# A change to a kernel

A Trainium2 kernel in Tile. Each change is traced through the code before it is run; then its result is given, and at the end why.

## The inputs

From the reference program:

~~~python
kernel_name = 'mk_decoder_preln_d1_seqx_r4_e81e9e'
~~~

The reference program's inputs, by name, type and shape:

~~~text
x: float32 [16, 256, 256]
ctx_1024: float32 [16, 256, 256]
L0_attn_W_qkv: float32 [16, 256, 48]
L0_attn_W_out: float32 [16, 16, 256]
L0_xattn_ifgate_w: float32 [16, 768]
L0_xattn_ifgate_b: float32 [16]
L0_xattn_outnorm_w: float32 [256]
L0_ffn_router_w: float32 [256, 8]
L0_ffn_router_b: float32 [8]
L0_ffn_expert_up: float32 [8, 1024, 256]
L0_ffn_expert_down: float32 [8, 256, 1024]
~~~

## The kernel

This version passes the check below. Parts that the changes do not touch are left out, as marked.

~~~python
import math
from contextlib import ExitStack
import numpy as np
import concourse.bass as bass
import concourse.tile as tile
from concourse import mybir
from concourse.bass_utils import run_bass_kernel_spmd
from concourse.masks import make_identity
from concourse._compat import with_exitstack
F32 = mybir.dt.float32
I32 = mybir.dt.int32
SP, PE, ACT = mybir.EngineType.SP, mybir.EngineType.PE, mybir.EngineType.Activation
AF = mybir.ActivationFunctionType
ALU = mybir.AluOpType
AX = mybir.AxisListType
PSUM = bass.MemoryType.PSUM
P = 128
B, S, D = 16, 256, 256
NA, HA = 16, 16
NQ = NA // 4
NX, HX = 8, 32
E, FF = 8, 1024
SC = S // P
DC = D // P
FC = FF // P
GB = 8
UB = 4
TB = 256
HP = 32
PB = 3
UT = UB * SC
EARLY = 2
SUB = TB // P
REGION = B * S
TOKENS = B * S
ROW = D + E + 1
def halves(u):
    return (2 * u * UB * S - E * (P - 1)) // P + 1
HALF = [halves(1)]
PAIR = [(halves(2) - HALF[0] - E) // 2]
# ... lines 41 to 43 left out
FIRST = HALF[0]
SECOND = FIRST + PAIR[0]
THIRD = SECOND + PAIR[1]
NBLK = THIRD + PAIR[2] + HALF[1]
GAP = 12
UPS = 3
SPARE = 3
AHEAD = 4
CAP = 15.0
LN_EPS = 1e-5
NORM_EPS = 1e-6
BACKEND_EPS = 5e-5
# ... lines 56 to 71 left out
):
    nc = tc.nc
    const = ctx.enter_context(tc.tile_pool(name="const", bufs=1))
    xpool = ctx.enter_context(tc.tile_pool(name="x", bufs=1))
    dram = ctx.enter_context(tc.tile_pool(name="dram", bufs=1, space=bass.MemoryType.DRAM))
    nc.scalar.preload_act_table_set("natural_log_exp_and_others")
    xs = []
    for g in range(B // GB):
        xg = xpool.tile([P, GB, SC, ROW], F32, tag=f"x{g}", name=f"x{g}")
        xs.append(xg)
    def load(b):
        nc.sync.dma_start(out=xs[b // GB][:, b % GB, :, :D], in_=x[b].rearrange("(c p) d -> p c d", p=P))
    def xtile(b, c):
        return xs[b // GB][:, b % GB, c, :D]
    ident = const.tile([P, P], F32, name="ident")
    make_identity(nc, ident)
    ones = const.tile([P, P], F32, name="ones")
    nc.gpsimd.memset(ones, 1.0)
    later = const.tile([P, P], F32, name="later")
# ... lines 91 to 94 left out
    follows = const.tile([P, E, UT], F32, name="follows")
    nc.vector.memset(follows, 1.0)
    nc.vector.memset(follows[:, :, 0], 0.0)
    mask_a = const.tile([P, SC, P], F32, name="mask_a")
# ... lines 99 to 103 left out
    gain = const.tile([P, D], F32, name="gain")
    wrout_sb = const.tile([P, DC, HP], F32, name="wrout_sb")
    nc.vector.memset(wrout_sb, 0.0)
    brout_sb = const.tile([P, E], F32, name="brout_sb")
    def counted(shape, pattern, base, by_partition, name):
        i = const.tile([P, NBLK], I32, tag="counted", name=f"{name}_i")[:, : math.prod(shape[1:])]
        if len(shape) == 3:
            i = i.rearrange("p (a b) -> p a b", a=shape[1])
        nc.gpsimd.iota(i, pattern=pattern, base=base, channel_multiplier=by_partition)
        f = const.tile(shape, F32, name=name)
        nc.gpsimd.tensor_copy(f, i)
        return f
# ... lines 116 to 125 left out
    table = dram.tile([E * REGION + TB, ROW], F32, tag="table", name="table")
    acc = out.rearrange("b s d -> (b s) d")
    free = const.tile([P, E], F32, name="free")
    nc.vector.tensor_copy(free, regions)
    given = const.tile([P, E], F32, name="given")
    turn = const.tile([P, E], F32, name="turn")
    nc.vector.memset(given, 0.0)
    def statistics(b, mv, rstd):
        for c in range(SC):
            st = lstm.tile([P, 6], F32, tag="st", name="st", bufs=4)
            nc.vector.bn_stats(st, xtile(b, c))
            nc.vector.bn_aggr(mv[:, c, :], st)
        nc.vector.tensor_scalar(rstd, mv[:, :, 1], LN_EPS, None, ALU.add)
        nc.scalar.activation(rstd, rstd, AF.Ln)
        nc.scalar.activation(rstd, rstd, AF.Exp, scale=-0.5)
    def normalized(xn, b, mv, rstd, engine=nc.gpsimd):
        for c in range(SC):
            engine.tensor_scalar(
                xn[:, c, :], xtile(b, c), mv[:, c, 0:1], rstd[:, c : c + 1], ALU.subtract, ALU.mult
            )
    def transposed(pool, src):
        ps = pool.tile([P, DC, S], F32, tag="t", name="ps_t")
        for dc in range(DC):
            for c in range(SC):
                nc.tensor.transpose(ps[:, dc, c * P : (c + 1) * P], src(c, dc), ident)
        return ps
    mixers = ExitStack()
    lstm = mixers.enter_context(tc.tile_pool(name="lstm", bufs=2))
    ps_t = ctx.enter_context(tc.tile_pool(name="ps_t", bufs=2, space=PSUM))
    attention = ExitStack()
    ps_p = attention.enter_context(tc.tile_pool(name="ps_p", bufs=3, space=PSUM))
    singles = []
    def bank(shape, name):
        if singles:
            return singles[0].tile(shape, F32, tag="s", name=name)
        ps = ps_p.tile([P, 2, 512], F32, tag="s", name=name)[:, 0, : math.prod(shape[1:])]
        if len(shape) == 3:
            return ps.rearrange("p (a b) -> p a b", a=shape[1])
        if len(shape) == 4:
            return ps.rearrange("p (a b c) -> p a b c", a=shape[1], b=shape[2])
        return ps
    def four(name):
        if singles:
            tiles = [singles[0].tile([P, 3 * P], F32, tag="s", name=name) for _ in range(4)]
            return tiles, [(slice(h, h + 1), t[:, None, :]) for h, t in enumerate(tiles)]
        pairs_ = [ps_p.tile([P, 2, 512], F32, tag="s", name=name)[:, :, : 3 * P] for _ in range(2)]
        return [p[:, h, :] for p in pairs_ for h in range(2)], [
            (slice(2 * j, 2 * j + 2), p) for j, p in enumerate(pairs_)
        ]
    att = attention.enter_context(tc.tile_pool(name="att", bufs=2, side="right"))
    big = attention.enter_context(tc.tile_pool(name="big", bufs=1, side="right"))
    extra = const.tile([P, 1], F32, name="extra")
    nc.vector.tensor_reduce(extra, ident.rearrange("p (g h) -> p g h", h=HP)[:, :, HA], AX.X, ALU.add)
    ks = []
    for i in range(2):
        kt = big.tile([P, NQ, S], F32, tag=f"kt{i}", name=f"kt{i}")
        nc.vector.tensor_copy(kt.rearrange("p q s -> p (q s)"), extra.to_broadcast([P, NQ * S]))
        ks.append(kt)
    wqk_in = lstm.tile([P, DC, 2 * NA * HA], F32, tag="mb", name="wqk_in")
    wv_sb = big.tile([P, DC, NA * HA], F32, tag="wv_sb", name="wv_sb")
    wout_sb = lstm.tile([P, 2, D], F32, tag="xn", name="wout_sb", bufs=3)
# ... lines 187 to 196 left out
    wqk_sb = big.tile([P, DC, NA, 2, HA], F32, tag="wqk_sb", name="wqk_sb")
    for dc in range(DC):
        (nc.scalar.copy if dc == 0 else nc.vector.tensor_copy)(
            wqk_sb[:, dc].rearrange("p n j h -> p j n h"),
            wqk_in[:, dc].rearrange("p (j n h) -> p j n h", j=2, h=HA),
        )
    vs, mxs = [], []
    for i in range(2):
        v = big.tile([P, SC, NA, HP], F32, tag=f"v{i}", name=f"v{i}")
# ... lines 206 to 208 left out
    for i in range(2):
        m = big.tile([P, SC, HP], F32, tag=f"mxs{i}", name=f"mxs{i}")
        nc.gpsimd.memset(m, 0.0)
        mxs.append(m)
    wq = const.tile([P, SC, NA], F32, name="wq")
    def output_sums():
        ps = ps_t.tile([P, D], F32, tag="t", name="ps_wsum")
        for c in range(2):
            nc.tensor.matmul(ps, lhsT=ones, rhs=wout_sb[:, c, :], start=c == 0, stop=c == 1)
        own = const.tile([P, P // NA], F32, name="own")
        nc.vector.tensor_reduce(own, ident.rearrange("p (i l) -> p i l", l=NA), AX.X, ALU.add)
        for c in range(SC):
            wsel = big.tile([P, NA, P // NA], F32, tag="wsel", name="wsel")
# ... lines 222 to 225 left out
            nc.vector.tensor_reduce(wq[:, c, :], wsel, AX.X, ALU.add)
    def step(f, *args):
        return lambda: f(*args)
    seq, quads = {}, {}
    pace = [None]
    def start1(b):
        mv = lstm.tile([P, SC, 2], F32, tag="mv1", name="mv1")
        rstd = lstm.tile([P, SC], F32, tag="rstd1", name="rstd1")
        statistics(b, mv, rstd)
        xn = lstm.tile([P, SC, D], F32, tag="xn", name="xn", bufs=3)
        normalized(xn, b, mv, rstd, nc.gpsimd if b else nc.vector)
        seq[b] = {"xn": xn}
    def turn1(b):
        xn = seq[b]["xn"]
        ps = transposed(ps_t, lambda c, dc: xn[:, c, dc * P : (dc + 1) * P])
        xnt = att.tile([P, DC, S], F32, tag="xnt", name="xnt", bufs=1)
        nc.scalar.copy(xnt, ps)
        seq[b]["xnt"] = xnt
    def project(b, half):
        xnt = seq[b]["xnt"]
        if half == 0:
            seq[b]["qt"] = att.tile([P, NQ, S], F32, tag="qt", name="qt")
        ps = ps_t.tile([P, 2, S], F32, tag="t", name="ps_qk")
# ... lines 249 to 265 left out
    def project_v(b):
        xnt = seq[b]["xnt"]
        ps = ps_t.tile([P, SC, D], F32, tag="t", name="ps_v")
        for c in range(SC):
            for dc in range(DC):
                nc.tensor.matmul(
                    ps[:, c, :], lhsT=xnt[:, dc, c * P : (c + 1) * P], rhs=wv_sb[:, dc, :],
                    start=dc == 0, stop=dc == DC - 1,
                )
        nc.scalar.copy(vs[b % 2][:, :, :, :HA], ps.rearrange("p c (n h) -> p c n h", n=NA))
    def rows(h):
        return slice(HP * h, HP * h + HP)
    def diagonals(p):
        for block in (p[:, :, :P], p[:, :, S:]):
            i = nc.gpsimd.affine_select(
                out=block, in_=block, compare_op=ALU.is_ge, fill=0.0, base=0,
                pattern=[[0, 4], [1, P]], channel_multiplier=-1,
            )
        pace[0] = i.ins
    def maxima(k):
        b, quad = divmod(k, NQ)
        qt, kt, mx = seq[b]["qt"], ks[b % 2], mxs[k % 2]
        ps = [ps_p.tile([P, 2, 512], F32, tag="s", name="ps_s") for _ in range(2)]
        def channels(h):
            return slice(HP * h, HP * h + HA)
# ... lines 291 to 300 left out
        less = att.tile([P, 4, SC, P], F32, tag="less", name="less", bufs=1)
        off = att.tile([P, 4], F32, tag="off", name="off")
# ... lines 303 to 311 left out
        rowed = att.tile([P, SC, HP], F32, tag="rowed", name="rowed")
# ... lines 313 to 320 left out
    def weights(k):
        b, quad = divmod(k, NQ)
        kt, qt = ks[b % 2], seq[b]["qt"]
        p = att.tile([P, 4, 3 * P], F32, tag="p", name="p", bufs=PB)
# ... lines 325 to 337 left out
    def values(k):
        b, quad = divmod(k, NQ)
        p, v = quads[k]["p"], vs[b % 2]
        if quad == 0:
            seq[b]["avt"] = att.tile([P, NQ, S], F32, tag="avt", name="avt", bufs=1)
        pa = ps_t.tile([P, S], F32, tag="t", name="ps_av")
# ... lines 344 to 355 left out
    def by_token(b):
        avt = seq[b]["avt"]
        for c in range(SC):
            ps = ps_t.tile([P, NA, HP], F32, tag="t", name="ps_o")
# ... lines 360 to 364 left out
            rs = att.tile([P, NA], F32, tag="rs", name="rs")
# ... lines 366 to 372 left out
    def reorder(g):
        outs = {}
        def gather(c, h0):
            if h0 == 0:
                outs[c] = lstm.tile([P, P, HA], F32, tag="mb", name="o")
            ps = bank([P, P, 4], "ps_r")
            for h in range(4):
                nc.tensor.transpose(
                    ps[:, :, h], avs[g][:, c, h0 + h, :, :].rearrange("p b n -> p (b n)"), ident
                )
            nc.scalar.copy(outs[c][:, :, h0 : h0 + 4], ps)
        def spread(c, i0, sc):
            ps = bank([P, 4, GB, NA], "ps_x")
            for i in range(4):
                nc.tensor.transpose(
                    ps[:, i].rearrange("p b n -> p (b n)"),
                    outs[c][:, (i0 + i) * NA + sc * 8 :, :][:, :8, :].rearrange("p l h -> p (l h)"),
                    ident,
                )
            at = c * 8 + i0
            dst = xs[g][:, :, sc, :D].rearrange("p b (n i) -> p b n i", i=NA)[:, :, :, at : at + 4]
            nc.vector.tensor_tensor(dst, ps.rearrange("p i b n -> p b n i"), dst, ALU.add)
        gathers = [step(gather, c, h0) for c in range(SC) for h0 in range(0, HA, 4)]
        spreads = [step(spread, c, i0, sc) for c in range(SC) for i0 in (0, 4) for sc in range(SC)]
        return gathers, spreads
    wg = lstm.tile([P, 2 * DC, HP], F32, tag="wg", name="wg", bufs=1)
    nc.gpsimd.memset(wg, 0.0)
    wg_in = lstm.tile([P, 3 * DC, 2 * NX], F32, tag="wg_in", name="wg_in", bufs=1)
# ... lines 401 to 403 left out
    bg = lstm.tile([P, 1], F32, tag="bg", name="bg", bufs=1)
# ... lines 405 to 408 left out
    less_cap = lstm.tile([P, 1], F32, tag="less_cap", name="less_cap", bufs=1)
    nc.gpsimd.memset(less_cap, -CAP)
    sumcol = lstm.tile([P, HP], F32, tag="sumcol", name="sumcol", bufs=1)
# ... lines 412 to 414 left out
    def load2(b):
        cin = lstm.tile([P, SC, D], F32, tag="cin", name="cin", bufs=UB + 2)
        nc.sync.dma_start(out=cin, in_=cx[b].rearrange("(c p) d -> p c d", p=P))
        mix.setdefault(b, {})["cin"] = cin
    def quick(b):
        return nc.vector if b >= GB else nc.gpsimd
    def start2(b):
        mv = lstm.tile([P, SC, 2], F32, tag="mv2", name="mv2")
        rstd = lstm.tile([P, SC], F32, tag="rstd2", name="rstd2")
        statistics(b, mv, rstd)
        xn = lstm.tile([P, SC, D], F32, tag="xn", name="xn2", bufs=3)
        normalized(xn, b, mv, rstd, quick(b))
        mix.setdefault(b, {})["xn"] = xn
    def turn2(b):
        m = mix[b]
        m["qt"] = lstm.tile([P, DC, S], F32, tag="qt2", name="qt2", bufs=UB + 1)
        m["ct"] = lstm.tile([P, DC, S], F32, tag="ct2", name="ct2", bufs=UB + 1)
        ps = transposed(ps_t, lambda c, dc: m["cin"][:, c, dc * P : (dc + 1) * P])
        nc.vector.tensor_copy(m["ct"], ps)
        ps = transposed(ps_t, lambda c, dc: m["xn"][:, c, dc * P : (dc + 1) * P])
        nc.scalar.copy(m["qt"], ps)
    def gates(u):
        pg = ps_t.tile([P, S], F32, tag="t", name="ps_g")
        for k in range(2 * DC):
            for j in range(UB):
                m = mix[u * UB + j]
                nc.tensor.matmul(
                    pg[rows(j), :], lhsT=wg[:, k, :], rhs=m["qt" if k < DC else "ct"][:, k % DC, :],
                    start=k == 0, stop=k == 2 * DC - 1, tile_position=(0, HP * j), skip_group_check=True,
                )
        r = lstm.tile([P, 2, S], F32, tag="r", name="r", bufs=1)
# ... lines 446 to 451 left out
        cs = lstm.tile([P, S], F32, tag="cs", name="cs", bufs=1)
        nc.vector.tensor_tensor_scan(cs, ones[:, :1].to_broadcast([P, S]), nl, 0.0, ALU.mult, ALU.add)
        unit[u] = r, cs
    def gates_together(u):
        r, cs = unit[u]
        ps = ps_t.tile([P, S], F32, tag="t", name="ps_gt")[: P - NX]
        nc.tensor.matmul(ps, lhsT=ident[:, NX:], rhs=cs, start=True, stop=True)
        lf = r[:, 1, :]
        nc.scalar.copy(lf[: P - NX], ps)
        a = lstm.tile([P, S], F32, tag="a", name="a", bufs=1)
        nc.vector.scalar_tensor_tensor(a, r[:, 0, :], -2.0 * CAP, lf, ALU.mult, ALU.add)
        mm = lstm.tile([P, S], F32, tag="mm", name="mm", bufs=1)
        nc.vector.tensor_tensor_scan(mm, a, a, -3.0e38, ALU.max, ALU.max)
        nc.vector.tensor_tensor(cs, lf, mm, ALU.subtract)
        unit[u] = a, cs, mm
    def gates_out(u):
        a, cs, mm = unit[u]
        scratch = dram.tile([UB, NX, S], F32, tag=f"mm{u}", name=f"mm{u}")
        for j in range(UB):
            nc.sync.dma_start(out=scratch[j], in_=mm[HP * j : HP * j + NX, :])
        unit[u] = a, cs, scratch
    def gates_by_token(u):
        a, cs, scratch = unit[u]
        ps = ps_t.tile([P, 2, SC, P], F32, tag="t", name="ps_g2")
# ... lines 476 to 478 left out
        at = lstm.tile([P, SC, UB, NX], F32, tag="at", name="at")
        em = lstm.tile([P, SC, UB, NX], F32, tag="em", name="em")
        ps = ps.rearrange("p i c (j h) -> p i c j h", h=HP)[:, :, :, :, :NX]
        nc.vector.tensor_copy(at, ps[:, 0])
        nc.scalar.activation(em, ps[:, 1], AF.Exp, bias=less_cap[:, 0:1])
        nc.vector.tensor_scalar(em, em, BACKEND_EPS, None, ALU.add)
        unit[u] = at, em, scratch
    def maxima2(b):
        mb = lstm.tile([P, NX, S], F32, tag="mb", name="mb")
        nc.sync.dma_start(out=mb, in_=unit[b // UB][2][b % UB].partition_broadcast(P))
        mix[b]["mb"] = mb
        mix[b]["d"], mix[b]["ht"] = {}, {}
    def decay(b, dc):
        at, mb = unit[b // UB][0], mix[b]["mb"]
        d = lstm.tile([P, 4, 3 * P], F32, tag="d", name="d", bufs=PB)
        for h in range(4):
            n = 4 * dc + h
            j = b % UB
            nc.scalar.activation(d[:, h, :S], mb[:, n, :], AF.Exp, bias=at[:, 0, j, n : n + 1], scale=-1.0)
            nc.scalar.activation(d[:, h, S:], mb[:, n, P:], AF.Exp, bias=at[:, 1, j, n : n + 1], scale=-1.0)
        diagonals(d)
        mix[b]["d"][dc] = d
    def scores2(b, dc):
        m, d = mix[b], mix[b]["d"][dc]
        ps, parts_ = four("ps_sc")
# ... lines 504 to 516 left out
    def values2(b, dc):
        m = mix[b]
        cin, d = m["cin"], m["d"].pop(dc)
        m["ht"][dc] = lstm.tile([P, 2, S], F32, tag="ht", name="ht", bufs=3)
        ps = ps_t.tile([P, 2, S], F32, tag="t", name="ps_h")
        for i in range(2):
            for c in range(SC):
                for h in range(4):
                    n = 4 * dc + h
                    nc.tensor.matmul(
                        ps[rows(h), i, c * P :],
                        lhsT=cin[:, c, n * HX : (n + 1) * HX] if i == 0 else sumcol,
                        rhs=d[:, h, :S] if c == 0 else d[:, h, S:],
                        start=c == 0, stop=c == SC - 1, tile_position=(0, HP * h), skip_group_check=True,
                    )
        nc.scalar.copy(m["ht"][dc], ps)
    def finish(b):
        m, ht = mix[b], mix[b]["ht"]
        em = unit[b // UB][1]
        pd = ps_t.tile([P, SC, DC, P], F32, tag="t", name="ps_d")
        ps = ps_t.tile([P, SC, DC, P], F32, tag="t", name="ps_hn")
# ... lines 538 to 543 left out
        den = lstm.tile(shape, F32, tag="den", name="den")
# ... lines 545 to 551 left out
        sq = lstm.tile([P, SC * NX, HX], F32, tag="sq", name="sq", bufs=1)
        nc.scalar.activation(sq, flat, AF.Square)
        g = lstm.tile([P, SC * NX], F32, tag="g", name="g")
# ... lines 555 to 568 left out
    def layer3(b):
        u, j = divmod(b, UB)
        if j == 0:
            routed[u] = {
                "mv": lstm.tile([P, UT, 2], F32, tag="mv3", name="mv3"),
                "rstd": lstm.tile([P, UT], F32, tag="rstd3", name="rstd3"),
                "logit": lstm.tile([P, UT, E], F32, tag="logit", name="logit", bufs=1),
# ... lines 576 to 583 left out
    def scale3(b):
        u, j = divmod(b, UB)
        r = routed[u]
        for c in range(SC):
            i = SC * j + c
            quick(b).tensor_scalar(
                xtile(b, c), xtile(b, c), r["mv"][:, i, 0:1], r["rstd"][:, i : i + 1], ALU.subtract, ALU.mult
            )
    def turn3(b):
        ps = transposed(ps_t, lambda c, dc: xtile(b, c)[:, dc * P : (dc + 1) * P])
        xt = lstm.tile([P, DC, S], F32, tag="sq", name="xt3", bufs=1)
        nc.scalar.copy(xt, ps)
        routed[b // UB]["xt"] = xt
    def logits(b):
        u, j = divmod(b, UB)
        xt = routed[u]["xt"]
        if j == 0:
            routed[u]["rowed"] = lstm.tile([P, UB, P], F32, tag="r", name="rowed", bufs=1)
        ps = ps_t.tile([P, P], F32, tag="t", name="ps_l")
        for dc in range(DC):
            for c in range(SC):
                k = SC * dc + c
                nc.tensor.matmul(
                    ps[rows(k), :], lhsT=wrout_sb[:, dc, :], rhs=xt[:, dc, c * P : (c + 1) * P], start=True, stop=True,
                    tile_position=(0, HP * k), skip_group_check=True,
                )
        nc.scalar.copy(routed[u]["rowed"][:, j, :], ps)
    def logits_by_token(u):
        rowed, logit = routed[u]["rowed"], routed[u]["logit"]
        ps = ps_t.tile([P, UB, P], F32, tag="t", name="ps_lt")
        for j in range(UB):
            nc.tensor.transpose(ps[:, j, :], rowed[:, j, :], ident)
        logit = logit.rearrange("p (j c) e -> p j c e", c=SC)
        for dc in range(DC):
            part = ps.rearrange("p j (d c r) -> p d j c r", d=DC, c=SC)[:, dc, :, :, :E]
            other = logit if dc else brout_sb[:, None, None, :].to_broadcast([P, UB, SC, E])
            nc.vector.tensor_tensor(logit, part, other, ALU.add)
    def by_tile(t):
        return t[:, :, None].to_broadcast([P, UT, E])
    def by_expert(t):
        return t[:, None, :].to_broadcast([P, UT, E])
    def small(tag, shape=(P, UT, E), bufs=1):
        return lstm.tile(list(shape), F32, tag=tag, name=tag, bufs=bufs)
    def softmax3(u):
        logit = routed[u]["logit"]
        red = small("red", (P, UT))
        nc.vector.tensor_reduce(red, logit, AX.X, ALU.max)
        nc.vector.tensor_tensor(logit, logit, by_tile(red), ALU.subtract)
        nc.scalar.activation(logit, logit, AF.Exp)
    def choose(u):
        logit = routed[u]["logit"]
        red = small("red", (P, UT))
        nc.vector.tensor_reduce(red, logit, AX.X, ALU.add)
        nc.vector.reciprocal(red, red)
        prob = small("prob")
        nc.vector.tensor_tensor(prob, logit, by_tile(red), ALU.mult)
        chosen = lstm.tile([P, 2, UT, E], F32, tag="chosen", name="chosen", bufs=1)
        left = prob
        for k in range(2):
            red = small("red", (P, UT))
            nc.vector.tensor_reduce(red, left, AX.X, ALU.max)
            largest = small("largest")
            nc.vector.tensor_tensor(largest, left, by_tile(red), ALU.is_equal)
            nc.vector.tensor_tensor(largest, largest, by_expert(falling), ALU.mult)
            red = small("red", (P, UT))
            nc.vector.tensor_reduce(red, largest, AX.X, ALU.max)
            nc.vector.tensor_tensor(chosen[:, k], largest, by_tile(red), ALU.is_equal)
            if k == 0:
                left = small("left")
                nc.vector.scalar_tensor_tensor(left, chosen[:, 0], -2.0, prob, ALU.mult, ALU.add)
        by_e = small("sel", (P, E, UT))
        sel = by_e.rearrange("p e t -> p t e")
        nc.vector.tensor_tensor(sel, chosen[:, 0], chosen[:, 1], ALU.add)
        g, t0 = divmod(u * UT, GB * SC)
        weight = xs[g].rearrange("p b c r -> p (b c) r")[:, t0 : t0 + UT, D : D + E]
        nc.vector.tensor_tensor(weight, sel, prob, ALU.mult)
        sofar = small("sofar", (P, E, UT))
        nc.vector.tensor_tensor_scan(
            sofar.rearrange("p e t -> p (e t)"), follows.rearrange("p e t -> p (e t)"),
            by_e.rearrange("p e t -> p (e t)"), 0.0, ALU.mult, ALU.add,
        )
        routed[u].update(chosen=chosen, sel=by_e, sofar=sofar)
    def count(u):
        r = routed[u]
        ps = ps_t.tile([P, E * (UT + 1)], F32, tag="t", name="ps_n")
        before, total = ps[:, : E * UT], ps[:, E * UT :]
        nc.tensor.matmul(before, lhsT=ones, rhs=r["sofar"].rearrange("p e t -> p (e t)"), start=True, stop=False)
        nc.tensor.matmul(before, lhsT=later, rhs=r["sel"].rearrange("p e t -> p (e t)"), start=False, stop=True)
        nc.tensor.matmul(
            total, lhsT=ones, rhs=r["sofar"][:, :, UT - 1], start=True, stop=True, skip_group_check=True
        )
        before = before.rearrange("p (e t) -> p t e", t=UT)
        slot = small("slot")
        nc.vector.tensor_tensor(slot, before, by_expert(free), ALU.add)
        if u == 0:
            nc.tensor.matmul(
                ps[:, :E], lhsT=ones, rhs=r["sel"][:, :, 0], start=True, stop=True, skip_group_check=True
            )
            others = small("others", (P, E))
            nc.vector.tensor_tensor(turn, slot[:, 0, :], regions, ALU.subtract)
            nc.vector.tensor_tensor(others, numbers[:, 0, :], turn, ALU.subtract)
            nc.vector.tensor_tensor(turn, turn, ps[:, :E], ALU.subtract)
            nc.vector.scalar_tensor_tensor(turn, turn, float(P), others, ALU.add, ALU.subtract)
            nc.vector.tensor_tensor(turn, turn, r["sel"][:, :, 0], ALU.mult)
            nc.vector.tensor_tensor(turn, turn, others, ALU.add)
        nc.vector.tensor_tensor(free, free, total, ALU.add)
        mine = lstm.tile([P, 2, UT, E], F32, tag="mine", name="mine", bufs=1)
        nc.vector.tensor_tensor(mine, r["chosen"], slot[:, None].to_broadcast([P, 2, UT, E]), ALU.mult)
        placef = small("placef", (P, 2, UT))
        nc.vector.tensor_reduce(placef, mine, AX.X, ALU.add)
        place = lstm.tile([P, 2, UT], I32, tag="place", name="place")
        nc.vector.tensor_copy(place, placef)
        r["place"] = place
    def send(place, row):
        i = nc.gpsimd.indirect_dma_start(
            out=table, out_offset=bass.IndirectOffsetOnAxis(ap=place, axis=0), in_=row, in_offset=None,
            bounds_check=E * REGION - 1, oob_is_err=False,
        )
        if pace[0] is not None and not singles:
            tc.add_manual_dep(
                i.ins, pace[0].name, mybir.DependencyInfo(mybir.DependencyClass.Sync, mybir.DependencyReason.DATA),
                reason="rows go to the table one by one",
            )
        for other in sent:
            tc.declare_no_dep(i.ins, other, reason="the slots of any two rows differ")
        for other in fetched:
            tc.declare_no_dep(i.ins, other, reason="blocks given out before have no slot that was still free")
        sent.append(i.ins)
    def send_tile(u, i, k):
        g, t0 = divmod(u * UT, GB * SC)
        source = xs[g].rearrange("p b c r -> p (b c) r")
        send(routed[u]["place"][:, k, i : i + 1], source[:, t0 + i, :])
    plans, blk = {}, {}
    def plan(pool, ids, size, last=False):
        n, name = len(ids), f"p{ids[0]}"
        k = size // P
        def tile_(tag, shape, own=False):
            return pool.tile(list(shape), F32, tag=f"{tag}{name if own else ''}", name=tag, bufs=1)
        def count_over(have, cnt, nt):
            over = tile_("over", (P, E, TOKENS // P))[:, :, :nt]
            nc.vector.tensor_tensor(
                over, cnt[:, :, None].to_broadcast([P, E, nt]),
                thresholds[:, None, :nt].to_broadcast([P, E, nt]), ALU.is_gt,
            )
            nc.vector.tensor_reduce(have, over, AX.X, ALU.add)
        cnt, have = tile_("cnt", (P, E)), tile_("have", (P, E))
        nc.vector.tensor_tensor(cnt, free, regions, ALU.subtract)
        if not last:
            nc.vector.tensor_scalar(cnt, cnt, 0.5 - P, None, ALU.add)
        count_over(have, cnt, TOKENS // P)
        nc.vector.tensor_tensor(have, have, given, ALU.subtract)
        if k > 1:
            nc.vector.tensor_scalar(cnt, have, 0.5 - k, float(P) / k, ALU.add, ALU.mult)
            count_over(have, cnt, TOKENS // size)
        end, begin = tile_("end", (P, E)), tile_("begin", (P, E))
        nc.vector.tensor_tensor_scan(end, ones[:, :1].to_broadcast([P, E]), have, 0.0, ALU.mult, ALU.add)
        nc.vector.tensor_tensor(begin, end, have, ALU.subtract)
        shape = [P, n, E]
        one, tmp = tile_("one", shape, True), tile_("tmp", shape, True)
        at = blocks[:, :n, None].to_broadcast(shape)
        nc.vector.tensor_tensor(one, at, begin[:, None, :].to_broadcast(shape), ALU.is_ge)
        nc.vector.tensor_tensor(tmp, at, end[:, None, :].to_broadcast(shape), ALU.is_lt)
        nc.vector.tensor_tensor(one, one, tmp, ALU.mult)
        origin = tile_("origin", (P, E))
        nc.vector.scalar_tensor_tensor(origin, begin, -float(k), given, ALU.mult, ALU.add)
        nc.vector.scalar_tensor_tensor(origin, origin, float(P), regions, ALU.mult, ALU.add)
        which = tile_("which", (P, 2, n), True)
        nc.vector.tensor_tensor(tmp, one, falling[:, None, :].to_broadcast(shape), ALU.mult)
        nc.vector.tensor_reduce(which[:, 0, :], tmp, AX.X, ALU.add)
        nc.vector.tensor_tensor(tmp, one, origin[:, None, :].to_broadcast(shape), ALU.mult)
        nc.vector.tensor_reduce(which[:, 1, :], tmp, AX.X, ALU.add)
        nc.vector.scalar_tensor_tensor(which[:, 1, :], blocks[:, :n], float(size), which[:, 1, :], ALU.mult, ALU.add)
        if last:
            used = tile_("used", (P, n))
            nc.vector.tensor_reduce(used, one, AX.X, ALU.add)
            nc.vector.tensor_scalar(which[:, 1, :], which[:, 1, :], -float(E * REGION), None, ALU.add)
            nc.vector.tensor_tensor(which[:, 1, :], which[:, 1, :], used, ALU.mult)
            nc.vector.tensor_scalar(which[:, 1, :], which[:, 1, :], float(E * REGION), None, ALU.add)
        nc.vector.tensor_scalar(which[:, 0, :], which[:, 0, :], -1.0, float(E), ALU.mult, ALU.add)
        nc.vector.tensor_scalar(which[:, 0, :], which[:, 0, :], float(E - 1), None, ALU.min)
        whichi = pool.tile([P, 2, n], I32, tag=f"whichi{name}", name="whichi", bufs=1)
        nc.vector.tensor_copy(whichi, which)
        if not last:
            nc.vector.tensor_scalar(end, end, float(n), None, ALU.min)
            nc.vector.tensor_scalar(begin, begin, float(n), None, ALU.min)
            nc.vector.tensor_tensor(end, end, begin, ALU.subtract)
            nc.vector.scalar_tensor_tensor(given, end, float(k), given, ALU.mult, ALU.add)
        for i, b in enumerate(ids):
            plans[b] = one[:, i : i + 1, :], whichi[:1, :, i : i + 1], len(sent)
            blk[b] = {"n": k}
    def mixing(group, slow):
        b0, b1 = group * GB, (group + 1) * GB
        ready = b0 + UB
        u = b0 // UB
        def pause(n):
            return [None] * (n if slow else 0)
        first = [step(load2, b) for b in range(b0, ready)] + [step(start2, b0)]
        for b in range(b0, ready):
            if b + 1 < ready:
                first.append(step(start2, b + 1))
            first.append(step(turn2, b))
        first += [step(gates, u), None, None] + pause(4) + [step(gates_together, u), None]
        first += [step(gates_out, u), step(gates_by_token, u), None]
        first += [step(maxima2, b0)] + pause(2)
        units = [[(b, dc) for b in range(v * UB, (v + 1) * UB) for dc in range(DC)] for v in (u, u + 1)]
        gap = [(None, None)] * (GAP if slow else 0)
        halves = units[0] + gap + units[1]
        n, n0 = len(halves), len(units[0]) + len(gap)
        second = {
            0: [(load2, ready), (start2, ready)],
            1: [(load2, ready + 1), (turn2, ready), (start2, ready + 1)],
            2: [(turn2, ready + 1), (start2, ready + 2)],
            4: [(load2, ready + 2), (turn2, ready + 2), (start2, ready + 3)],
            5: [(load2, ready + 3)],
            6: [(turn2, ready + 3), (gates, u + 1)],
        }
        if slow:
            second = {
                0: [(load2, ready)],
                1: [(load2, ready + 1)],
                4: [(load2, ready + 2)],
                6: [(load2, ready + 3)],
                8: [(start2, ready)],
                9: [(turn2, ready), (start2, ready + 1)],
                10: [(turn2, ready + 1), (start2, ready + 2)],
                11: [(turn2, ready + 2), (start2, ready + 3)],
                12: [(turn2, ready + 3)],
                17: [(gates, u + 1)],
            }
        second[n0 - 1] = [(gates_out, u + 1), (gates_by_token, u + 1)]
        end = [(4, finish), (2, values2)] if slow else [(2, values2), (3, finish)]
        lags = ((1, scores2), *end, (5, layer3), (7, scale3), (8, turn3), (9, logits))
        sooner = ((1, scores2), *end, (4, layer3), (5, scale3), (6, turn3), (7, logits))
        rest, outgoing, part, v = [], [], 0, u
        for i in range(n + 16):
            at, waiting = len(rest), len(outgoing)
            if i == n0 - 1:
                rest.append(step(gates_together, u + 1))
            if i < n and halves[i][0] is not None:
                b, dc = halves[i]
                rest.append(step(decay, b, dc))
                if dc == DC - 1 and b + 1 < b1 and b + 1 != ready:
                    rest.append(step(maxima2, b + 1))
            for lag, f in [(lag, f) for both in zip(lags, sooner) for lag, f in sorted(set(both))]:
                if not 0 <= i - lag < n or halves[i - lag][0] is None:
                    continue
                b, dc = halves[i - lag]
                if (lag, f) not in (lags if slow or b >= ready else sooner):
                    continue
                if f in (scores2, values2):
                    rest.append(step(f, b, dc))
                elif dc == DC - 1:
                    rest.append(step(f, b))
                    if f is logits and (b + 1) % UB == 0:
                        v = b // UB
                        rest += pause(1) + [step(logits_by_token, v), step(softmax3, v)] + pause(1)
                        rest += [step(choose, v)] + pause(2) + [step(count, v)] + pause(1)
                        outgoing = [step(send_tile, v, c, k) for c in range(UT) for k in range(2)]
            among = not slow and v == u
            now, some = rest[at:], min(4, waiting if among else len(outgoing))
            del rest[at:]
            for j in range(some):
                rest += now[j * len(now) // some : (j + 1) * len(now) // some] if among else now if j == 0 else []
                rest.append(outgoing.pop(0))
            if not some:
                rest += now
            elif not outgoing:
                rest += [step(f, *args) for f, *args in plans_of[v]]
                if slow:
                    part = part or len(rest)
            rest += [step(*x) for x in second.get(i, [])]
            if i == n0 - 1:
                rest.append(step(maxima2, ready))
            if not slow and i == n + n // 2 - 1:
                part = len(rest)
        return first, rest[:part], rest[part:]
    avs = {}
    def attend_next(k):
        b, quad = divmod(k, NQ)
        if k < B * NQ:
            maxima(k)
        if b + 1 < B:
            if quad == 0:
                turn1(b + 1)
            elif quad < NQ - 1:
                project(b + 1, quad - 1)
        if 0 <= k - 2 < B * NQ:
            weights(k - 2)
        if 0 <= k - 4 < B * NQ:
            done, part = divmod(k - 4, NQ)
            if done % GB == 0 and part == 0:
                avs[done // GB] = big.tile([P, SC, HA, GB, NA], F32, tag="av", name="av")
            values(k - 4)
        if b + 1 < B and quad == NQ - 1:
            project_v(b + 1)
        if 0 <= k - 4 < B * NQ and part == NQ - 1:
            by_token(done)
        if quad == NQ - 2 and b + 2 < B:
            start1(b + 2)
    for b in range(2):
        start1(b)
    turn1(0)
    for i in range(2):
        project(0, i)
    project_v(0)
    output_sums()
    nc.vector.tensor_scalar(gain, gain, 1.0, None, ALU.add)
    k0 = GB * NQ + 4
    last = B * NQ + 4
    def take(steps):
        f = steps.pop(0)
        if f is not None:
            f()
    def take_evenly(steps, done, total):
        while steps and (all_steps - len(steps)) * total < all_steps * done:
            take(steps)
    for k in range(k0):
        attend_next(k)
    tail = NBLK - SPARE - THIRD
    pairs = [THIRD + (2 * i + 1) * tail // (2 * PAIR[2]) for i in range(PAIR[2])]
    rests = [i for i in range(THIRD, NBLK) if i not in pairs]
    late = []
    plans_of = [
        [(lambda: plan(lstm, list(range(FIRST)), P),)],
        [(lambda: plan(moe, list(range(FIRST, SECOND)), TB),)],
        [(lambda: plan(moe, list(range(SECOND, THIRD)), TB),), (lambda: make_pads(),)],
        [
            (lambda: send_pads(),), (lambda: plan(moe, pairs, TB),), (lambda: plan(moe, rests, P, True),),
            (lambda: make_room(),),
        ],
    ]
    gathers, spreads = reorder(0)
    first, rest, end = mixing(0, False)
    steps, kept = gathers + spreads + first + rest, end
    all_steps = len(steps)
    for k in range(k0, last):
        attend_next(k)
        take_evenly(steps, k + 1 - k0, last - k0 - EARLY)
    gathers, spreads = reorder(1)
    for f in gathers:
        f()
    attention.close()
    singles.append(ctx.enter_context(tc.tile_pool(name="ps_s", bufs=6, space=PSUM)))
    moe = ctx.enter_context(tc.tile_pool(name="moe", bufs=2, side="right", reuse_waits="tile"))
    unused = []
    def make_pads():
        pad = moe.tile([P, ROW], F32, tag="pad", name="pad", bufs=1)
        unused.append(pad)
        nc.gpsimd.memset(pad, 0.0)
        nc.vector.tensor_copy(pad[:, D + E :], numbers[:, 0, :1])
        i = nc.sync.dma_start(out=table[E * REGION : E * REGION + P], in_=pad)
        for other in sent + fetched:
            tc.declare_no_dep(i.ins, other, reason="these rows are behind all regions")
    def send_pads():
        ends = moe.tile([P, E], F32, tag="ends", name="ends", bufs=1)
        nc.vector.tensor_scalar(ends, regions, float(REGION), None, ALU.add)
        padf = moe.tile([P, E], F32, tag="padf", name="padf", bufs=1)
        nc.vector.tensor_tensor(padf, turn, free, ALU.add)
        beyond = moe.tile([P, E], F32, tag="beyond", name="beyond", bufs=1)
        nc.vector.tensor_tensor(beyond, padf, ends, ALU.is_ge)
        nc.vector.scalar_tensor_tensor(padf, beyond, 1e6, padf, ALU.mult, ALU.add)
        padi = moe.tile([P, E], I32, tag="padi", name="padi", bufs=1)
        nc.vector.tensor_copy(padi, padf)
        for e in range(E):
            send(padi[:, e : e + 1], unused[0])
    def load_rows(i):
        n = blk[i]["n"]
        s = nc.values_load(plans[i][1][:, 1], engines=[SP], min_val=0, max_val=E * REGION)
        r = moe.tile([P, SUB, ROW], F32, tag="rows", name="rows", bufs=3)
        f = nc.sync.dma_start(out=r[:, :n], in_=table[bass.ds(s, n * P)].rearrange("(c p) d -> p c d", p=P))
        for other in sent[plans[i][2] :]:
            tc.declare_no_dep(f.ins, other, reason="the block's slots were taken when it was given out")
        fetched.append(f.ins)
        blk[i]["r"] = r
    def load_up(i):
        e = nc.values_load(plans[i][1][:, 0], engines=[SP], min_val=0, max_val=E - 1)
        pool = late[0] if i >= THIRD else moe
        up = pool.tile([P, DC, FF], F32, tag="up", name="up", bufs=UPS if pool is moe else AHEAD + 1)
        nc.sync.dma_start(out=up, in_=wup[bass.ds(e, 1)].rearrange("o p c f -> p (o c) f"))
        blk[i].update(up=up, e=e)
    def load_down(i):
        pool = late[0] if i >= THIRD else moe
        down = pool.tile([P, FC, D], F32, tag="down", name="down")
        nc.sync.dma_start(out=down, in_=wdown[bass.ds(blk[i]["e"], 1)].rearrange("o p c d -> p (o c) d"))
        blk[i]["down"] = down
    def turn_block(i):
        m = blk[i]
        n, r = m["n"], m["r"]
        ps = ps_t.tile([P, DC, n * P], F32, tag="t", name="ps_r")
        for dc in range(DC):
            for c in range(n):
                nc.tensor.transpose(ps[:, dc, c * P : (c + 1) * P], r[:, c, dc * P : (dc + 1) * P], ident)
        xt = moe.tile([P, DC, TB], F32, tag="xt", name="xt")
        nc.vector.tensor_copy(xt[:, :, : n * P], ps)
        w = moe.tile([P, SUB, E], F32, tag="w", name="w", bufs=1)
        nc.vector.tensor_tensor(w[:, :n], r[:, :n, D : D + E], plans[i][0].to_broadcast([P, n, E]), ALU.mult)
        wt = moe.tile([P, SUB], F32, tag="wt", name="wt", bufs=6)
        nc.vector.tensor_reduce(wt[:, :n], w[:, :n], AX.X, ALU.add)
        to = moe.tile([P, SUB], I32, tag="to", name="to", bufs=6)
        nc.vector.tensor_copy(to[:, :n], r[:, :n, D + E])
        h = moe.tile([P, FC * TB], F32, tag="h", name="h")
        m.update(xt=xt, wt=wt, to=to, h=h[:, : FC * n * P].rearrange("p (f t) -> p f t", f=FC))
    def up_part(i, part, direct):
        m = blk[i]
        t = m["n"] * P
        k = 2 * TB // t
        ps = bank([P, k, t], "ps_u")
        for j in range(k):
            f = part * k + j
            for dc in range(DC):
                nc.tensor.matmul(
                    ps[:, j, :], lhsT=m["up"][:, dc, f * P : (f + 1) * P], rhs=m["xt"][:, dc, :t],
                    start=dc == 0, stop=dc == DC - 1,
                )
        h = m["h"][:, part * k : (part + 1) * k, :]
        if direct:
            nc.scalar.activation(h, ps, AF.Gelu)
        else:
            nc.vector.tensor_copy(h, ps)
    def gelu_block(i):
        h = blk[i]["h"].rearrange("p f t -> p (f t)")
        nc.scalar.activation(h, h, AF.Gelu)
    def down_part(i, c):
        m = blk[i]
        ps = bank([P, D], "ps_d")
        for f in range(FC):
            nc.tensor.matmul(
                ps, lhsT=m["h"][:, f, c * P : (c + 1) * P], rhs=m["down"][:, f, :], start=f == 0, stop=f == FC - 1
            )
        y = moe.tile([P, D], F32, tag="y", name="y", bufs=4)
        nc.vector.tensor_scalar(y, ps, m["wt"][:, c : c + 1], None, ALU.mult)
        a = nc.gpsimd.indirect_dma_start(
            out=acc, out_offset=bass.IndirectOffsetOnAxis(ap=m["to"][:, c : c + 1], axis=0),
            in_=y, in_offset=None, bounds_check=TOKENS - 1, oob_is_err=True, compute_op=ALU.add,
        )
        if c:
            tc.declare_no_dep(a.ins, added[-1], reason="the tokens of an expert's slots differ")
        added.append(a.ins)
    def make_room():
        mixers.close()
        late.append(ctx.enter_context(tc.tile_pool(name="late", bufs=AHEAD + 1, reuse_waits="tile")))
    first, rest, end = mixing(1, True)
    contexts = first[:UB]
    start = spreads + first[UB:]
    begin = []
    while kept or start:
        begin += start[:1] + kept[:1]
        start, kept = start[1:], kept[1:]
    parts = [(0, FIRST - 6, begin), (FIRST - 6, SECOND - 3, rest), (SECOND - 3, THIRD - 3, end)]
    def size(i0, i1):
        return sum(1 if i < FIRST else 2 for i in range(i0, i1))
    with tc.manual_schedule(engines={PE, ACT, SP}):
        for f in contexts:
# ... lines 1037 to 1047 left out
        for i in range(most + 1):
# ... lines 1049 to 1052 left out
            if i + 2 >= THIRD:
# ... lines 1054 to 1056 left out
                while downs < min(i + AHEAD, most):
                    load_down(downs)
                    downs += 1
            if i - 1 >= 0 and not blk[i - 1].get("direct"):
                gelu_block(i - 1)
                if i < THIRD - 2:
                    nc.scalar.preload_act_table_set("natural_log_exp_and_others")
            if i < most:
                blk[i]["direct"] = direct
                work += [step(up_part, i, part, direct) for part in range(2 * blk[i]["n"])]
            if i + 2 < THIRD:
                work.append(step(load_up, i + 2))
            if i + 1 < most:
                work.append(step(turn_block, i + 1))
            if i >= 1:
                work += [step(down_part, i - 1, c) for c in range(blk[i - 1]["n"])]
            i0, i1, steps = next((x for x in parts if x[0] <= i < x[1]), (0, 1, []))
            if i == i0:
                all_steps = len(steps)
            for j, f in enumerate(work):
                f()
                if j:
                    over = size(i0, i) * len(work) + size(i, i + 1) * (j + 1)
                    take_evenly(steps, over, size(i0, i1) * len(work))
            if i + 1 < THIRD:
                load_down(i + 1)
# ... lines 1083 to 1096 left out
):
# ... lines 1098 to 1117 left out
    args = [
        nc.dram_tensor(k, v.shape, mybir.dt.from_np(v.dtype), kind="ExternalInput").ap() for k, v in arrays.items()
    ]
    args.append(nc.dram_tensor("out_x", (B, S, D), F32, kind="ExternalOutput").ap())
# ... lines 1122 to 1126 left out
~~~

## The check

Each version is built for the chip and then run in the instruction-level simulator with its race detector on. The run must end, and the outputs must be finite and agree with the reference within bounds. A version can fail by a data race, a semaphore race, a deadlock, NaN or inf, wrong values, a read of memory that it has not written, or a refusal by the build. The simulator fills memory that was never written with NaN and refuses most reads of bytes that still belong to an earlier tile. Tile gives a tile its slot at its first write; tiles of one tag take their slots in the order in which the code first writes them, while other ready work may be reordered; a deadlock over slots is found when the kernel is built.

## Change 1, to the kernel above

~~~diff
--- before.py
+++ after.py
@@ -784,7 +784,7 @@
             first.append(step(turn2, b))
         first += [step(gates, u), None, None] + pause(4) + [step(gates_together, u), None]
         first += [step(gates_out, u), step(gates_by_token, u), None]
-        first += [step(maxima2, b0)] + pause(2)
+        first += [step(maxima2, b0)] + pause(4)
         units = [[(b, dc) for b in range(v * UB, (v + 1) * UB) for dc in range(DC)] for v in (u, u + 1)]
         gap = [(None, None)] * (GAP if slow else 0)
         halves = units[0] + gap + units[1]
@@ -808,17 +808,19 @@
                 10: [(turn2, ready + 1), (start2, ready + 2)],
                 11: [(turn2, ready + 2), (start2, ready + 3)],
                 12: [(turn2, ready + 3)],
-                17: [(gates, u + 1)],
+                14: [(gates, u + 1)],
             }
-        second[n0 - 1] = [(gates_out, u + 1), (gates_by_token, u + 1)]
+        second[n0 - (2 if slow else 1)] = [(gates_out, u + 1), (gates_by_token, u + 1)]
         end = [(4, finish), (2, values2)] if slow else [(2, values2), (3, finish)]
         lags = ((1, scores2), *end, (5, layer3), (7, scale3), (8, turn3), (9, logits))
         sooner = ((1, scores2), *end, (4, layer3), (5, scale3), (6, turn3), (7, logits))
         rest, outgoing, part, v = [], [], 0, u
         for i in range(n + 16):
             at, waiting = len(rest), len(outgoing)
-            if i == n0 - 1:
+            if i == n0 - (2 if slow else 1):
                 rest.append(step(gates_together, u + 1))
+            if i in (1, n0 + 1):
+                rest += pause(3)
             if i < n and halves[i][0] is not None:
                 b, dc = halves[i]
                 rest.append(step(decay, b, dc))
@@ -833,6 +835,8 @@
                 if f in (scores2, values2):
                     rest.append(step(f, b, dc))
                 elif dc == DC - 1:
+                    if f is logits and len(rest) - at < 3:
+                        rest += pause(2)
                     rest.append(step(f, b))
                     if f is logits and (b + 1) % UB == 0:
                         v = b // UB
~~~

### Trace

1. The hunks, in order.
 - `pause(4)` after `maxima2(b0)`: two more `None` steps when slow, no buffer.
 - Slow `gates(u + 1)` moves from key 17 to key 14: touches PSUM tag "t" and bufs=1 tags "r" and "cs".
 - `second[n0 - (2 if slow else 1)]`: `gates_out` and `gates_by_token` one trip sooner when slow; tags "at", "em", the DRAM scratch.
 - `gates_together` likewise; tags "a", "mm".
 - `pause(3)` at i = 1 and n0+1, and `pause(2)` before `logits` in short trips: only `None` steps.

2. Pauses. `take` does `if f is not None: f()`, and `pause` returns an empty list when not slow. Slow lists grow by `None` entries, which changes pacing but not step order. The `now` slicing partitions the list by indices j*len//some, so no step is lost. In the fast call nothing changes, since `2 if slow else 1` gives 1 there. These hunks close.

3. Trip numbers for `mixing(1, True)`: b0=8, u=2, ready=12. A unit has UB*DC = 8 entries, the gap is 12, so n0=20 and n=28. The `gates_together` and `gates_out` trip goes from 19 to 18. `maxima2(ready)` is appended at trip 19, after `gates_out` wrote the scratch at trip 18, so its source is written. `a`, `cs` and `mm` of unit 2 were last used by `gates_out(2)` and `gates_by_token(2)`, both in `first`. This closes.

4. Are the inputs of `gates(3)` at trip 14 ready? It reads `mix[12..15]` "qt" and "ct". The table has `turn2(ready)` at 9, then 10, 11, and `turn2(ready + 3)` at 12. All four precede trip 14 in code, so the data exist.

5. Is tag "r" free at trip 14? It has two kinds of user, both bufs=1: `r = lstm.tile([P, 2, S], F32, tag="r", name="r", bufs=1)` in `gates`, and `routed[u]["rowed"] = lstm.tile([P, UB, P], F32, tag="r", name="rowed", bufs=1)` in `logits`. One slot of 2048 bytes per partition serves both.
 - Unit 2's dc=1 entries are trips 1, 3, 5, 7. Slow lag 9 puts `logits` for b=8, 9, 10, 11 at trips 10, 12, 14, 16.
 - `rowed` is first written at trip 10 by `nc.scalar.copy(routed[u]["rowed"][:, j, :], ps)`.
 - It is last written at trip 16 (j=3) and last read by `logits_by_token(2)`, also trip 16: `nc.tensor.transpose(ps[:, j, :], rowed[:, j, :], ident)`.
 - The old key 17 came after that read. Key 14 falls after j=2 and before j=3.

6. Can the new `r` wait harmlessly? The release of `rowed` depends on all its accessors, so the first write of `r` waits for the trip-16 transposes on PE. Those need the trip-16 ACT copy of j=3. The calls run under `tc.manual_schedule(engines={PE, ACT, SP})`, and `gates` is called before those `logits`. The writers of `r` are in the partly omitted part of `gates` (lines 446 to 451). `gates_together` uses `r[:, 0, :]` and `r[:, 1, :]` as the results of the gate nonlinearity, with `-2.0 * CAP` as a factor, and the scan consumes `nl`. The Trainium skill on ScalarE gives transcendentals to that engine alone, so an exp or ln on `r` or its source is an ACT instruction within `gates`.

7. With ACT holding the code's order, the trip-14 ACT instruction on `r` waits for the slot; the slot waits for the trip-16 transposes; those wait for the trip-16 ACT copy, which stands behind the trip-14 instruction. That is a cycle. If the first writer were VectorE alone, which is not in the manual set, other ready vector work might pass; but any ACT instruction in `gates` that depends on `r` meets the same cycle.

8. The fast call, for comparison: `gates(1)` is at trip 6, `gates_together` at trip 7 reads `r` for the last time, and `sooner` lag 7 first writes `rowed` at trip 8. No overlap. Also `gates(2)` in `first`, interleaved with `kept`: `logits(7)` and `logits_by_token(1)` lie at trip 24, at the head of `kept`, while `gates(2)` is entry 16 of `start`. `rowed` of unit 1 is read before it. That closes.

9. Weighing: data order, scratch and pauses hold. The overlap of `r` with a live `rowed` in one slot is independent of timing, given in-order ACT. No wrong data can arise first, because Tile makes the new tile wait. The forecast is a slot deadlock found at the build; the residual doubt is the unseen writers of `r`.

Verdict before the run: it deadlocks (chance of passing: 5 in 100).

### Result

The version deadlocked.

~~~text
DeadlockException: Deadlock detected!
Tile r_7873 (needed by I-7874, InstActivation from kernel.py::447) is waiting for a slot of tag 'r' (without tag= or offset=, a tile's tag is its name) of pool 'lstm' (bufs=1); all of that tag's slots are held by rowed_7605.
Tile down_7974 (needed by I-7975, InstDMACopy from kernel.py::971) is waiting for a slot of tag 'down' (without tag= or offset=, a tile's tag is its name) of pool 'moe' (bufs=2); all of that tag's slots are held by down_7640, down_7814.
If the tiles on a line above must be live at the same time, raise bufs= for their tag or give some of them another tag.
  line 1126, in kernel: with tile.TileContext(nc) as tc:
~~~

## Trying a fix

Steps 5 to 7 found it: `r_7873`, wanted by InstActivation I-7874 (line 447), meets `rowed_7605` in the one slot of 'r'; `down_7974` is stuck behind it. Key 14 is the fault. `gates(u + 1)` must follow `logits_by_token(2)` of trip 16; key 16 does, keeping one trip's gain without another buffer.

~~~diff
--- before.py
+++ after.py
@@ -809,5 +809,5 @@
                 11: [(turn2, ready + 2), (start2, ready + 3)],
                 12: [(turn2, ready + 3)],
-                14: [(gates, u + 1)],
+                16: [(gates, u + 1)],
             }
         second[n0 - (2 if slow else 1)] = [(gates_out, u + 1), (gates_by_token, u + 1)]
~~~

Entries of `second` are appended after the trip's own steps, so `gates(3)` now follows both the last `logits` copy and the transposes that read `rowed`. It still precedes `gates_together` at trip 18, and `maxima2(12)` at trip 19 follows the scratch writes. No space is added. The remaining risk is a second conflict, through left-out lines or the altered pauses, that the deadlock hid; the printed tags show none. Chance of passing: 90 in 100.

The patched version passed the check.

The run confirms that key 16 closes the slot cycle; the patched version was not run on a chip. The patch cures the fault and gives up two of the three trips by which `gates(3)` moved; all other hunks stay, none tested alone. The tries' "must follow" holds only while the two share a slot: a tag of its own for `rowed` in `logits` would be another place to mend, for 2048 more bytes per partition; it was not tried, and the printed text does not show whether that space is free.

## Why change 1 failed

Two tiles of one tag with `bufs=1` cannot be live at once: on engines held to the code's order, neither the last access to the older tile nor anything it waits for may stand behind the first write of the newer one on that write's engine. The rule stands in `bufs=1` at both `lstm.tile` calls and in Tile's slot release. Before the change, `17: [(gates, u + 1)]` protected these lines, one trip after the last read of `rowed`.

On a chip. The build stops while the instructions are being ordered, so no program exists and nothing reaches a chip.

The trace in hindsight. The forecast was right, and for the real cause. Steps 5 and 7 decided it, and their counts hold. Step 6 is inexact on one point: `gates_together` does not use all of `r[:, 1, :]` as a result of the gate nonlinearity, since `nc.scalar.copy(lf[: P - NX], ps)` first overwrites its first 120 partitions. The conclusion does not rest on this.

Step 6 inferred from left-out lines of `gates` that an ACT instruction touches `r`; the message confirms it. Step 7's reliance on ACT keeping the code's order rested on the name `manual_schedule`; the deadlock supports it. The `down` wait went unmentioned. Step 3's closing of `a`, `cs` and `mm` leans partly on left-out lines of `gates_by_token`. The patched version keeps `gates_together` and `gates_out` at trip 18 and passed, which agrees with that closing.

To carry over. When a step is moved earlier in a hand-ordered schedule, list every tile that shares a tag with a tile the step writes, including tiles from other functions, and count them against `bufs`. Where all slots are taken, check that on the engines held to code order the last access to the tile that must give up its slot comes before the moved step's first write.
